# A change to a kernel

A Trainium2 kernel in raw Bass. Each change is traced through the code before it is run; then its result is given, and at the end why.

## The inputs

The reference program's inputs, by name, type and shape:

~~~text
x: float32 [32, 128, 128]
ctx_1024: float32 [32, 128, 128]
mask_BxS2_bf0: bool [32, 128]
g_xattn: float32 [1]
g_ffn: float32 [1]
L0_xattn_Wq: float32 [128, 1024]
L0_xattn_Wk: float32 [128, 1024]
L0_xattn_Wv: float32 [128, 1024]
L0_xattn_Wo: float32 [1024, 128]
L0_xattn_bo: float32 [128]
L0_ffn_W_fc: float32 [512, 128]
L0_ffn_b_fc: float32 [512]
L0_ffn_A_fc: float32 [16, 128]
L0_ffn_B_fc: float32 [512, 16]
L0_ffn_W_proj: float32 [128, 512]
L0_ffn_b_proj: float32 [128]
L0_ffn_A_proj: float32 [16, 512]
L0_ffn_B_proj: float32 [128, 16]
~~~

## The kernel

This version passes the check below.

~~~python
from contextlib import ExitStack
import concourse.bass as bass
import concourse.mybir as mybir
import numpy as np
F32 = mybir.dt.float32
F32R = mybir.dt.float32r
ALU = mybir.AluOpType
ACT = mybir.ActivationFunctionType
AX = mybir.AxisListType
RMAX = bass.bass_isa.ReduceOp.max
P = 128
BATCHES, HEADS, DH = 32, 16, 64
INNER = HEADS * DH
FF, RANK = 512, 16
CHUNKS = FF // P
SCALE = DH ** -0.5
EPS = 1e-5
FMAX = float(np.finfo(np.float32).max)
QMAX = 127.0
LORA_SCALE = 2.0
ROUND = 12582912.0
PAIRS = BATCHES // 2
STEP_HEADS = 8
STEPS = BATCHES * HEADS // STEP_HEADS
BODY = 8
LEAD = 3
JOBS = 14
JOB = ([("turn", 0), ("turn", 1)] + [("u", n) for n in range(4)] + [("v", 0), ("v", 1)]
       + [("u", n) for n in range(4, 8)] + [("v", 2), ("v", 3)])
SLOT_JOBS = [[0, 1, 2, 3], [4, 5, 6], [7, 8, 9], [10, 11, 12, 13]]
SPLITS = [n for n, (kind, _) in enumerate(JOB) if kind != "v"]
NSPLIT = len(SPLITS)
GROUPS = BATCHES // 4
def splits_before(n):
    return sum(m < n for m in SPLITS)
def exists(i, c, end=STEPS, per=BODY):
    return not isinstance(i, int) or 0 <= per * i + c < end
def reused(i, c):
    return not isinstance(i, int) or 2 * i + c >= 2
def build(nc, x, ctx, mask, g_xattn, g_ffn, Wq, Wk, Wv, Wo, bo, W_fc, b_fc, A_fc, B_fc, W_proj,
          b_proj, A_proj, B_proj, out):
    st = ExitStack()
    with st:
        def sb(name, shape, dt=F32):
            return st.enter_context(nc.sbuf_tensor(name, shape, dt))
        def sem(name):
            return st.enter_context(nc.semaphore(name))
        X = sb("X", [P, BATCHES * P])
        C = sb("C", [P, 2, 2 * P])
        maskb = sb("maskb", [P, BATCHES * P], mybir.dt.uint8)
        ident = sb("ident", [P, P])
        causal = sb("causal", [P, P])
        bias = sb("bias", [P, 2, P])
        xn = sb("xn", [P, 2, 2 * P])
        tT_hi = sb("tT_hi", [P, 2, 4 * P], F32R)
        tT_lo = sb("tT_lo", [P, 2, 4 * P], F32R)
        u_hi = sb("u_hi", [P, 2, HEADS, 2 * P], F32R)
        u_lo = sb("u_lo", [P, 2, HEADS, 2 * P], F32R)
        v = sb("v", [P, 2, 2, INNER])
        masked = sb("masked", [P, 2, STEP_HEADS, P])
        prob = sb("prob", [P, 2, STEP_HEADS, P])
        probT = sb("probT", [P, 2, STEP_HEADS, P])
        headT = sb("headT", [P, 2, 4 * P])
        rowmax = sb("rowmax", [P, 2, STEP_HEADS])
        negmax = sb("negmax", [P, 2, STEP_HEADS])
        rowsum = sb("rowsum", [P, 2, STEP_HEADS])
        invsum = sb("invsum", [P, 2, STEP_HEADS])
        stats = sb("stats", [P, 4, 6])
        meanvar = sb("meanvar", [P, 4, 2])
        rstd = sb("rstd", [P, 4])
        power = sb("power", [P, 4])
        M_hi = sb("M_hi", [P, HEADS, P], F32R)
        M_lo = sb("M_lo", [P, HEADS, P], F32R)
        Wv_raw = sb("Wv_raw", [P, INNER])
        Wv_hi = sb("Wv_hi", [P, INNER], F32R)
        Wv_lo = sb("Wv_lo", [P, INNER], F32R)
        Wo_sb = sb("Wo_sb", [P, INNER // P, P])
        gates = sb("gates", [P, 2])
        gbias = sb("gbias", [P, 2, P])
        Wf = sb("Wf", [P, 2, FF])
        Wt = sb("Wt", [P, 2, FF])
        W1_hi = sb("W1_hi", [P, FF], F32R)
        W1_lo = sb("W1_lo", [P, FF], F32R)
        W2T = sb("W2T", [P, CHUNKS, P])
        bfc = sb("bfc", [P, CHUNKS])
        Afc = sb("Afc", [RANK, P])
        Apr = sb("Apr", [RANK, FF])
        Bfc = sb("Bfc", [P, CHUNKS, RANK])
        Bpr = sb("Bpr", [P, RANK])
        BT = sb("BT", [RANK, FF + P])
        wabs = sb("wabs", [P, 6])
        wall = sb("wall", [P, 2])
        wscale = sb("wscale", [P, 4])
        Wq_sb, Wk_sb = (probT[:, n].rearrange("p h j -> p (h j)") for n in range(2))
        WqT, WkT = (prob[:, n] for n in range(2))
        hid = v[:, :].rearrange("p a b (f t) -> p a (b f) t", f=2)
        xn2 = masked[:, :].rearrange("p a (b c) j -> p a b (c j)", b=2)[:, :, 0]
        yout = masked[:, :].rearrange("p a (b c) j -> p a b (c j)", b=2)[:, :, 1]
        x2T_hi = u_hi[:, 0, 0:4].rearrange("p (a b) t -> p a (b t)", a=2)
        x2T_lo = u_lo[:, 0, 0:4].rearrange("p (a b) t -> p a (b t)", a=2)
        S0, S1, T0, T1, J0, J1, OB, YB = (
            st.enter_context(nc.psum_tensor(n, [P, 512], F32))
            for n in ("S0", "S1", "T0", "T1", "J0", "J1", "OB", "YB"))
        score_bank, turn_bank, job_bank = (S0, S1), (T0, T1), (J0, J1)
        (ld_wq, ld_wk, ld_x0, ld_c0, ld_x1, ld_c1, ld_mask, ld_wv, ld_wo, ld_bias, ld_gate, ld_ffn,
         ld_lora) = (sem(n) for n in (
             "ld_wq", "ld_wk", "ld_x0", "ld_c0", "ld_x1", "ld_c1", "ld_mask", "ld_wv", "ld_wo",
             "ld_bias", "ld_gate", "ld_ffn", "ld_lora"))
        (ident_set, consts_set, w_turned, wqT_ready, wkT_ready, m_ready, m_hi_ready, m_lo_ready,
         wv_hi_ready, wv_lo_ready, gates_ready, wo_ready, gbias_ready, bT_turned, bT_ready,
         lora_ready, wprep, wmax_ready, wm_turned, w1_hi_ready, w12_ready) = (sem(n) for n in (
             "ident_set", "consts_set", "w_turned", "wqT_ready", "wkT_ready", "m_ready",
             "m_hi_ready", "m_lo_ready", "wv_hi_ready", "wv_lo_ready", "gates_ready", "wo_ready",
             "gbias_ready", "bT_turned", "bT_ready", "lora_ready", "wprep", "wmax_ready",
             "wm_turned", "w1_hi_ready", "w12_ready"))
        (scores_done, masked_done, negmax_done, exp_done, inv_done, prob_done, turned_done,
         probT0_done, probT1_done, heads_done, headT_done, y_done, x_done, bias_done, job_done,
         job_hi_done, job_lo_done, ln_stats, ln_rstd, ln_done, resid_done) = (sem(n) for n in (
             "scores_done", "masked_done", "negmax_done", "exp_done", "inv_done", "prob_done",
             "turned_done", "probT0_done", "probT1_done", "heads_done", "headT_done", "y_done",
             "x_done", "bias_done", "job_done", "job_hi_done", "job_lo_done", "ln_stats", "ln_rstd",
             "ln_done", "resid_done"))
        (f_stats, f_rstd, f_norm, f_turned, f_hi, f_lo, f_up, f_gelu, f_down, f_out, f_resid,
         stored0, stored1) = (sem(n) for n in (
             "f_stats", "f_rstd", "f_norm", "f_turned", "f_hi", "f_lo", "f_up", "f_gelu", "f_down",
             "f_out", "f_resid", "stored0", "stored1"))
        stored = (stored0, stored1)
        passed = sem("passed")
        block = st.enter_context(nc.Block())
        x_v = x.rearrange("b p d -> p b d")
        c_v = ctx.rearrange("b p d -> p b d")
        out_v = out.rearrange("b p d -> p b d")
        X_b = X[:, :].rearrange("p (b d) -> p b d", d=P)
        FIRST = 4
        @block.sync
        def _(sp):
            sp.dma_start(Wk_sb, Wk).then_inc(ld_wk, 16)
            def load_ctx(i, c):
                if c >= 2:
                    sp.wait_ge(job_done, JOBS * (2 * i + c - 2) + 2)
                sp.dma_start(C[:, c % 2, :].rearrange("p (b d) -> p b d", d=P),
                             c_v[:, bass.ds(4 * i + 2 * c, 2), :]).then_inc((ld_c0, ld_c1)[c % 2], 16)
            load_ctx(0, 0)
            sp.dma_start(maskb[:, :], mask.rearrange("(a b) j -> a (b j)", a=1)
                         .to_broadcast([P, BATCHES * P])).then_inc(ld_mask, 16)
            sp.dma_start(Wo_sb[:, :, :], Wo.rearrange("(q p) d -> p q d", p=P)).then_inc(ld_wo, 16)
            sp.dma_start(Wf[:, 0, :].rearrange("p (c d) -> p c d", d=P),
                         W_fc.rearrange("(c p) d -> p c d", p=P)).then_inc(ld_ffn, 16)
            sp.dma_start(Wf[:, 1, :], W_proj).then_inc(ld_ffn, 16)
            load_ctx(0, 1)
            sp.dma_start(X_b[:, FIRST:BATCHES], x_v[:, FIRST:BATCHES]).then_inc(ld_x1, 16)
            with sp.Fori(0, PAIRS // 2 - 1) as i:
                load_ctx(i, 2)
                load_ctx(i, 3)
            def store(i, c):
                sp.wait_ge(f_out, 2 * i + c + 1)
                sp.dma_start(out_v[:, bass.ds(8 * i + 4 * c, 4), :],
                             yout[:, c % 2].rearrange("p (b d) -> p b d", d=P))\
                    .then_inc(stored[c % 2], 16)
            with sp.Fori(0, GROUPS // 2) as i:
                store(i, 0)
                store(i, 1)
            sp.wait_ge(stored0, 16 * GROUPS // 2)
            sp.wait_ge(stored1, 16 * GROUPS // 2)
        @block.gpsimd
        def _(pool):
            pool.memset(ident[:, :], 0.0).then_inc(ident_set, 1)
            pool.memset(causal[:, :], 0.0).then_inc(consts_set, 1)
            pool.memset(power[:, :], -0.5).then_inc(consts_set, 1)
            pool.wait_ge(ident_set, 1)
            pool.affine_select(out=ident[:, :], in_=ident[:, :], compare_op=ALU.not_equal, fill=1.0,
                               base=0, pattern=[[-1, P]], channel_multiplier=1).then_inc(ident_set, 1)
            pool.wait_ge(consts_set, 1)
            pool.affine_select(out=causal[:, :], in_=causal[:, :], compare_op=ALU.is_ge, fill=-FMAX,
                               base=0, pattern=[[-1, P]], channel_multiplier=1).then_inc(consts_set, 1)
            pool.dma_start(gates[:, 0:1], g_xattn.rearrange("(a b) -> a b", a=1)
                           .to_broadcast([P, 1])).then_inc(ld_gate, 16)
            pool.dma_start(gates[:, 1:2], g_ffn.rearrange("(a b) -> a b", a=1)
                           .to_broadcast([P, 1])).then_inc(ld_gate, 16)
            pool.dma_start(gbias[:, 0, :], bo.rearrange("(a b) -> a b", a=1)
                           .to_broadcast([P, P])).then_inc(ld_bias, 16)
            pool.dma_start(gbias[:, 1, :], b_proj.rearrange("(a b) -> a b", a=1)
                           .to_broadcast([P, P])).then_inc(ld_bias, 16)
            pool.dma_start(Afc[:, :], A_fc).then_inc(ld_lora, 16)
            pool.dma_start(Apr[:, :], A_proj).then_inc(ld_lora, 16)
            pool.dma_start(Bfc[:, :, :], B_fc.rearrange("(c p) r -> p c r", p=P)).then_inc(ld_lora, 16)
            pool.dma_start(Bpr[:, :], B_proj).then_inc(ld_lora, 16)
            with nc.allow_non_contiguous_dma(reason="512 biases, once"):
                pool.dma_start(bfc[:, :], b_fc.rearrange("(c p) -> p c", p=P)).then_inc(ld_lora, 16)
            def pair_rstd(i, c):
                pool.wait_ge(ln_stats, 5 * (2 * i + c) + 5)
                mv = meanvar[:, 2 * (c % 2):2 * (c % 2) + 2, 1]
                pool.tensor_tensor(rstd[:, 2 * (c % 2):2 * (c % 2) + 2], mv, power[:, 0:2], ALU.pow)\
                    .then_inc(ln_rstd, 1)
            def pair_resid(i, c):
                pool.wait_ge(ln_done, 2 * i + c + 1)
                xp = X_b[:, bass.ds(4 * i + 2 * c, 2), :]
                pool.tensor_tensor(xp, xp, gbias[:, 0:1, :].to_broadcast([P, 2, P]), ALU.add)\
                    .then_inc(resid_done, 1)
            def normalise(i, c):
                for g in range(2):
                    pool.wait_ge(inv_done, 16 * i + 2 * c + g + 1)
                    pr = prob[:, c % 2, 4 * g:4 * g + 4, :]
                    pool.tensor_tensor(pr, pr, invsum[:, c % 2, 4 * g:4 * g + 4].unsqueeze(2)
                                       .to_broadcast([P, 4, P]), ALU.mult).then_inc(prob_done, 1)
            def slot(i, c):
                if c % 4 == 3 and exists(i, c // 4 + 2, PAIRS, 2):
                    pair_rstd(i, c // 4 + 2)
                if exists(i, c):
                    normalise(i, c)
                if c % 4 == 3 and exists(i, c // 4 + 2, PAIRS, 2):
                    pair_resid(i, c // 4 + 2)
            pool.wait_ge(consts_set, 3)
            pair_rstd(0, 0)
            pair_rstd(0, 1)
            pool.wait_ge(wprep, 6)
            pool.partition_all_reduce(wall[:, :], wabs[:, 4:6], P, RMAX).then_inc(wmax_ready, 1)
            pool.wait_ge(gbias_ready, 2)
            pair_resid(0, 0)
            pair_resid(0, 1)
            for c in range(LEAD):
                slot(0, c)
            with pool.Fori(0, STEPS // BODY - 1) as i:
                for c in range(LEAD, LEAD + BODY):
                    slot(i, c)
            for c in range(LEAD, BODY):
                slot(STEPS // BODY - 1, c)
            def group_rstd(i, c):
                pool.wait_ge(f_stats, 5 * (2 * i + c) + 5)
                pool.tensor_tensor(rstd[:, :], meanvar[:, :, 1], power[:, :], ALU.pow)\
                    .then_inc(f_rstd, 1)
            def group_resid(i, c):
                pool.wait_ge(f_norm, 2 * i + c + 1)
                xg = X_b[:, bass.ds(8 * i + 4 * c, 4), :]
                pool.tensor_tensor(xg, xg, gbias[:, 1:2, :].to_broadcast([P, 4, P]), ALU.add)\
                    .then_inc(f_resid, 1)
            with pool.Fori(0, GROUPS // 2) as i:
                for c in range(2):
                    group_rstd(i, c)
                    group_resid(i, c)
        @block.scalar
        def _(act):
            act.dma_start(Wq_sb, Wq).then_inc(ld_wq, 16)
            act.dma_start(X_b[:, 0:FIRST], x_v[:, 0:FIRST]).then_inc(ld_x0, 16)
            act.dma_start(Wv_raw[:, :], Wv).then_inc(ld_wv, 16)
            act.wait_ge(ld_gate, 32)
            act.activation(gates[:, :], gates[:, :], ACT.Tanh).then_inc(gates_ready, 1)
            for n in range(2):
                act.wait_ge(w_turned, n + 1)
                act.activation(WqT[:, 4 * n:4 * n + 4, :],
                               score_bank[n][:, :].rearrange("p (c d) -> p c d", d=P), ACT.Copy)\
                    .then_inc(wqT_ready, 1)
            act.wait_ge(ld_wv, 16)
            act.activation(Wv_hi[:, :], Wv_raw[:, :], ACT.Copy).then_inc(wv_hi_ready, 1)
            for n, bank in enumerate((J0, J1, OB, YB)):
                act.wait_ge(m_ready, n + 1)
                h0 = n % 2 + STEP_HEADS * (n // 2)
                act.activation(M_hi[:, h0:h0 + 7:2, :], bank[:, :].rearrange("p (h d) -> p h d", d=P),
                               ACT.Copy).then_inc(m_hi_ready, 1)
            def job_hi(i, c, n):
                kind, which = JOB[n]
                act.wait_ge(job_done, JOBS * (2 * i + c) + n + 1)
                par, bank = c % 2, job_bank[n % 2]
                if kind == "turn":
                    dst, src = tT_hi[:, par, 2 * P * which:2 * P * which + 2 * P], bank[:, 0:2 * P]
                elif kind == "u":
                    dst = u_hi[:, par, 2 * which:2 * which + 2, :]
                    src = bank[:, :].rearrange("p (h t) -> p h t", h=2)
                else:
                    dst = v[:, par, which // 2, 512 * (which % 2):512 * (which % 2) + 512]
                    src = bank[:, :]
                act.activation(dst, src, ACT.Copy).then_inc(job_hi_done, 1)
            def exps(i, c, g):
                act.wait_ge(negmax_done, 16 * i + 2 * c + g + 1)
                if c >= 2:
                    act.wait_ge(turned_done, 16 * i + 2 * (c - 2) + g + 1)
                for h in range(4 * g, 4 * g + 4):
                    e = act.activation(prob[:, c % 2, h, :], masked[:, c % 2, h, :], ACT.Exp,
                                       bias=negmax[:, c % 2, h:h + 1], scale=SCALE,
                                       accum_out=rowsum[:, c % 2, h:h + 1])
                e.then_inc(exp_done, 1)
            def probT_copy(i, c):
                act.wait_ge(turned_done, 16 * i + 2 * c + 1)
                if c >= 2:
                    act.wait_ge(heads_done, 8 * i + c - 1)
                act.activation(probT[:, c % 2, 0:4, :], T0[:, :].rearrange("p (h j) -> p h j", h=4),
                               ACT.Copy).then_inc(probT0_done, 1)
            def slot(i, c):
                jobs = SLOT_JOBS[c % 4] if exists(i, c // 4 + 1, PAIRS, 2) else []
                pn = c // 4 + 1
                if exists(i, c):
                    exps(i, c, 0)
                for n in jobs[0:1]:
                    job_hi(i, pn, n)
                if exists(i, c):
                    exps(i, c, 1)
                for n in jobs[1:2]:
                    job_hi(i, pn, n)
                if exists(i, c - 1):
                    probT_copy(i, c - 1)
                for n in jobs[2:]:
                    job_hi(i, pn, n)
            for n in range(JOBS):
                job_hi(0, 0, n)
            act.wait_ge(wm_turned, 1)
            act.activation(W1_hi[:, :], S0[:, :], ACT.Copy).then_inc(w1_hi_ready, 1)
            for c in range(LEAD):
                slot(0, c)
            with act.Fori(0, STEPS // BODY - 1) as i:
                for c in range(LEAD, LEAD + BODY):
                    slot(i, c)
            for c in range(LEAD, LEAD + BODY):
                slot(STEPS // BODY - 1, c)
            def turned_hi(i, c):
                act.wait_ge(f_turned, 2 * i + c + 1)
                act.activation(x2T_hi[:, c % 2], S0[:, :], ACT.Copy).then_inc(f_hi, 1)
            def gelu(i, c, f):
                act.wait_ge(f_up, 4 * (2 * i + c) + f + 1)
                if c >= 2:
                    act.wait_ge(f_down, 2 * i + c - 1)
                act.activation(hid[:, c % 2, f], turn_bank[f % 2][:, :], ACT.Gelu,
                               bias=bfc[:, f:f + 1]).then_inc(f_gelu, 1)
            def group(i, c):
                for f in range(CHUNKS):
                    if exists(i, c, GROUPS, 2):
                        gelu(i, c, f)
                if exists(i, c + 1, GROUPS, 2):
                    turned_hi(i, c + 1)
            act.wait_ge(ld_lora, 80)
            turned_hi(0, 0)
            group(0, 0)
            group(0, 1)
            with act.Fori(0, GROUPS // 2 - 2) as i:
                group(i, 2)
                group(i, 3)
            for c in (2, 3):
                group(GROUPS // 2 - 2, c)
        @block.vector
        def _(dve):
            def pair_stats(i, c):
                k = 5 * (2 * i + c)
                for r in range(2):
                    dve.bn_stats(stats[:, 2 * (c % 2) + r, :],
                                 X[:, bass.ds((4 * i + 2 * c + r) * P, P)]).then_inc(ln_stats, 1)
                dve.wait_ge(ln_stats, k + 2)
                dve.sem_inc(passed, 1)
                for r in range(2):
                    s = 2 * (c % 2) + r
                    dve.bn_aggr(meanvar[:, s, :], stats[:, s, :]).then_inc(ln_stats, 1)
                dve.wait_ge(ln_stats, k + 4)
                mv = meanvar[:, 2 * (c % 2):2 * (c % 2) + 2, 1]
                dve.tensor_scalar(mv, mv, EPS, None, ALU.add).then_inc(ln_stats, 1)
            def pair_norm(i, c):
                dve.wait_ge(ln_rstd, 2 * i + c + 1)
                for r in range(2):
                    s = 2 * (c % 2) + r
                    n = dve.tensor_scalar(xn[:, c % 2, P * r:P * r + P],
                                          X[:, bass.ds((4 * i + 2 * c + r) * P, P)],
                                          meanvar[:, s, 0:1], rstd[:, s:s + 1],
                                          ALU.subtract, ALU.mult)
                n.then_inc(ln_done, 1)
            def job_lo(i, c, n):
                kind, which = JOB[n]
                if kind == "v":
                    return
                dve.wait_ge(job_hi_done, JOBS * (2 * i + c) + n + 1)
                par, bank = c % 2, job_bank[n % 2]
                if kind == "turn":
                    cut = slice(2 * P * which, 2 * P * which + 2 * P)
                    dst, hi, src = tT_lo[:, par, cut], tT_hi[:, par, cut], bank[:, 0:2 * P]
                else:
                    cut = slice(2 * which, 2 * which + 2)
                    dst, hi = u_lo[:, par, cut, :], u_hi[:, par, cut, :]
                    src = bank[:, :].rearrange("p (h t) -> p h t", h=2)
                dve.tensor_tensor(dst, src, hi.bitcast(F32), ALU.subtract).then_inc(job_lo_done, 1)
            def batch_bias(i, c):
                dve.scalar_tensor_tensor(out=bias[:, c // 2 % 2, :],
                                         in0=maskb[:, bass.ds((4 * i + c // 2) * P, P)], scalar=-FMAX,
                                         in1=causal[:, :], op0=ALU.mult, op1=ALU.min)\
                    .then_inc(bias_done, 1)
            def mask_max(i, c, g):
                if g == 0:
                    dve.wait_ge(bias_done, 4 * i + c // 2 + 1)
                dve.wait_ge(scores_done, 16 * i + 2 * c + g + 1)
                if c >= 2:
                    dve.wait_ge(exp_done, 16 * i + 2 * (c - 2) + g + 1)
                dve.sem_inc(passed, 1)
                for n in range(4):
                    h = 4 * g + n
                    m = dve.tensor_tensor_reduce(masked[:, c % 2, h, :],
                                                 score_bank[g][:, n * P:n * P + P],
                                                 bias[:, c // 2 % 2, :], 1.0, -FMAX, ALU.add, ALU.max,
                                                 rowmax[:, c % 2, h:h + 1])
                m.then_inc(masked_done, 1)
                dve.wait_ge(masked_done, 16 * i + 2 * c + g + 1)
                cut = slice(4 * g, 4 * g + 4)
                dve.tensor_scalar(negmax[:, c % 2, cut], rowmax[:, c % 2, cut], -SCALE, None, ALU.mult)\
                    .then_inc(negmax_done, 1)
            def inverse(i, c, g):
                dve.wait_ge(exp_done, 16 * i + 2 * c + g + 1)
                cut = slice(4 * g, 4 * g + 4)
                dve.reciprocal(invsum[:, c % 2, cut], rowsum[:, c % 2, cut]).then_inc(inv_done, 1)
            def probT_copy(i, c):
                dve.wait_ge(turned_done, 16 * i + 2 * c + 2)
                if c >= 2:
                    dve.wait_ge(heads_done, 8 * i + c - 1)
                dve.tensor_copy(probT[:, c % 2, 4:8, :], T1[:, :].rearrange("p (h j) -> p h j", h=4))\
                    .then_inc(probT1_done, 1)
            def headT_copy(i, c):
                dve.wait_ge(heads_done, 8 * i + c + 1)
                dve.tensor_copy(headT[:, c % 2, :], OB[:, :]).then_inc(headT_done, 1)
            def add_y(i, c):
                dve.wait_ge(y_done, 8 * i + c + 1)
                dve.wait_ge(resid_done, 2 * i + c // 4 + 1)
                xb = X[:, bass.ds((4 * i + c // 2) * P, P)]
                dve.tensor_tensor(xb, YB[:, 0:P], xb, ALU.add).then_inc(x_done, 1)
            def slot(i, c):
                jobs = SLOT_JOBS[c % 4] if exists(i, c // 4 + 1, PAIRS, 2) else []
                pn = c // 4 + 1
                ln = c % 4 == 3 and exists(i, c // 4 + 2, PAIRS, 2)
                if exists(i, c) and c % 2 == 0:
                    batch_bias(i, c)
                if exists(i, c - 2):
                    headT_copy(i, c - 2)
                if exists(i, c):
                    mask_max(i, c, 0)
                if ln:
                    pair_stats(i, c // 4 + 2)
                for n in jobs[0:1]:
                    job_lo(i, pn, n)
                if exists(i, c):
                    mask_max(i, c, 1)
                if exists(i, c - 3) and c % 2 == 0:
                    add_y(i, c - 3)
                for n in jobs[1:2]:
                    job_lo(i, pn, n)
                if exists(i, c):
                    inverse(i, c, 0)
                if exists(i, c - 1):
                    probT_copy(i, c - 1)
                if exists(i, c):
                    inverse(i, c, 1)
                if ln:
                    pair_norm(i, c // 4 + 2)
                for n in jobs[2:]:
                    job_lo(i, pn, n)
            dve.wait_ge(ld_x0, 16)
            pair_stats(0, 0)
            for n in range(2):
                dve.wait_ge(w_turned, n + 3)
                dve.tensor_copy(WkT[:, 4 * n:4 * n + 4, :],
                                turn_bank[n][:, :].rearrange("p (c d) -> p c d", d=P))\
                    .then_inc(wkT_ready, 1)
            pair_norm(0, 0)
            pair_stats(0, 1)
            for n, bank in enumerate((J0, J1, OB, YB)):
                dve.wait_ge(m_hi_ready, n + 1)
                cut = slice(n % 2 + STEP_HEADS * (n // 2), n % 2 + STEP_HEADS * (n // 2) + 7, 2)
                dve.tensor_tensor(M_lo[:, cut, :], bank[:, :].rearrange("p (h d) -> p h d", d=P),
                                  M_hi[:, cut, :].bitcast(F32), ALU.subtract).then_inc(m_lo_ready, 1)
            dve.wait_ge(wv_hi_ready, 1)
            dve.tensor_tensor(Wv_lo[:, :], Wv_raw[:, :], Wv_hi[:, :].bitcast(F32), ALU.subtract)\
                .then_inc(wv_lo_ready, 1)
            pair_norm(0, 1)
            dve.wait_ge(gates_ready, 1)
            dve.wait_ge(ld_bias, 32)
            for n in range(2):
                dve.tensor_scalar(gbias[:, n, :], gbias[:, n, :], gates[:, n:n + 1], None, ALU.mult)\
                    .then_inc(gbias_ready, 1)
            dve.wait_ge(ld_wo, 16)
            dve.tensor_scalar(Wo_sb[:, :, :], Wo_sb[:, :, :], gates[:, 0:1], None, ALU.mult)\
                .then_inc(wo_ready, 1)
            dve.wait_ge(ld_ffn, 32)
            for n in range(2):
                dve.tensor_reduce(wabs[:, n:n + 1], Wf[:, n, :], AX.X, ALU.max).then_inc(wprep, 1)
                dve.tensor_reduce(wabs[:, 2 + n:3 + n], Wf[:, n, :], AX.X, ALU.min).then_inc(wprep, 1)
            dve.wait_ge(wprep, 4)
            for n in range(2):
                dve.scalar_tensor_tensor(out=wabs[:, 4 + n:5 + n], in0=wabs[:, 2 + n:3 + n], scalar=-1.0,
                                         in1=wabs[:, n:n + 1], op0=ALU.mult, op1=ALU.max)\
                    .then_inc(wprep, 1)
            for n in range(JOBS):
                job_lo(0, 0, n)
            dve.wait_ge(bT_turned, 1)
            dve.tensor_copy(BT[:, 0:FF], S0[0:RANK, :]).then_inc(bT_ready, 1)
            dve.tensor_copy(BT[:, FF:FF + P], S1[0:RANK, 0:P]).then_inc(bT_ready, 1)
            dve.wait_ge(wmax_ready, 1)
            dve.tensor_scalar(wscale[:, 0:2], wall[:, :], 1.0 / QMAX, None, ALU.mult).then_inc(wprep, 1)
            dve.wait_ge(wprep, 7)
            dve.reciprocal(wscale[:, 2:4], wscale[:, 0:2]).then_inc(wprep, 1)
            for n in range(2):
                dve.wait_ge(wprep, 8 + 3 * n)
                dve.tensor_scalar(Wt[:, n, :], Wf[:, n, :], wscale[:, 2 + n:3 + n], ROUND,
                                  ALU.mult, ALU.add).then_inc(wprep, 1)
                dve.wait_ge(wprep, 9 + 3 * n)
                dve.tensor_scalar(Wt[:, n, :], Wt[:, n, :], ROUND, QMAX, ALU.subtract, ALU.min)\
                    .then_inc(wprep, 1)
                dve.wait_ge(wprep, 10 + 3 * n)
                dve.tensor_scalar(Wt[:, n, :], Wt[:, n, :], -QMAX - 1, wscale[:, n:n + 1],
                                  ALU.max, ALU.mult).then_inc(wprep, 1)
            dve.wait_ge(lora_ready, 1)
            dve.wait_ge(wprep, 14)
            for n in range(2):
                dve.scalar_tensor_tensor(out=Wt[:, n, :], in0=turn_bank[n][:, :], scalar=LORA_SCALE,
                                         in1=Wt[:, n, :], op0=ALU.mult, op1=ALU.add).then_inc(wprep, 1)
            dve.wait_ge(w1_hi_ready, 1)
            dve.tensor_tensor(W1_lo[:, :], S0[:, :], W1_hi[:, :].bitcast(F32), ALU.subtract)\
                .then_inc(w12_ready, 1)
            dve.tensor_scalar(W2T[:, :, :], S1[:, :].rearrange("p (c d) -> p c d", d=P), gates[:, 1:2],
                              None, ALU.mult).then_inc(w12_ready, 1)
            dve.wait_ge(ld_mask, 16)
            dve.wait_ge(consts_set, 3)
            for c in range(LEAD):
                slot(0, c)
            dve.wait_ge(ld_x1, 16)
            with dve.Fori(0, STEPS // BODY - 1) as i:
                for c in range(LEAD, LEAD + BODY):
                    slot(i, c)
            for c in range(LEAD, LEAD + BODY):
                slot(STEPS // BODY - 1, c)
            def group_stats(i, c):
                k = 5 * (2 * i + c)
                for b in range(4):
                    s = dve.bn_stats(stats[:, b, :], X[:, bass.ds((8 * i + 4 * c + b) * P, P)])
                    s.then_inc(f_stats, 1) if b in (1, 3) else None
                dve.wait_ge(f_stats, k + 2)
                dve.sem_inc(passed, 1)
                for b in range(4):
                    s = dve.bn_aggr(meanvar[:, b, :], stats[:, b, :])
                    s.then_inc(f_stats, 1) if b in (1, 3) else None
                dve.wait_ge(f_stats, k + 4)
                dve.tensor_scalar(meanvar[:, :, 1], meanvar[:, :, 1], EPS, None, ALU.add)\
                    .then_inc(f_stats, 1)
            def group_norm(i, c):
                dve.wait_ge(f_rstd, 2 * i + c + 1)
                if c >= 2:
                    dve.wait_ge(f_turned, 2 * i + c - 1)
                for b in range(4):
                    n = dve.tensor_scalar(xn2[:, c % 2, b * P:b * P + P],
                                          X[:, bass.ds((8 * i + 4 * c + b) * P, P)],
                                          meanvar[:, b, 0:1], rstd[:, b:b + 1],
                                          ALU.subtract, ALU.mult)
                n.then_inc(f_norm, 1)
            def turned_lo(i, c):
                dve.wait_ge(f_hi, 2 * i + c + 1)
                dve.tensor_tensor(x2T_lo[:, c % 2], S0[:, :], x2T_hi[:, c % 2].bitcast(F32),
                                  ALU.subtract).then_inc(f_lo, 1)
            def group_out(i, c):
                dve.wait_ge(f_down, 2 * i + c + 1)
                dve.wait_ge(f_resid, 2 * i + c + 1)
                if reused(i, c):
                    dve.wait_ge(stored[c % 2], 16 * (i + c // 2))
                dve.tensor_tensor(yout[:, c % 2], job_bank[c % 2][:, :],
                                  X[:, bass.ds((8 * i + 4 * c) * P, 4 * P)], ALU.add)\
                    .then_inc(f_out, 1)
            def group(i, c):
                if exists(i, c - 1, GROUPS, 2):
                    group_out(i, c - 1)
                if exists(i, c + 1, GROUPS, 2):
                    turned_lo(i, c + 1)
                if exists(i, c + 2, GROUPS, 2):
                    group_stats(i, c + 2)
                    group_norm(i, c + 2)
            dve.wait_ge(x_done, BATCHES)
            group_stats(0, 0)
            group_norm(0, 0)
            group_stats(0, 1)
            group_norm(0, 1)
            turned_lo(0, 0)
            group(0, 0)
            group(0, 1)
            with dve.Fori(0, GROUPS // 2 - 2) as i:
                group(i, 2)
                group(i, 3)
            for c in (2, 3, 4):
                group(GROUPS // 2 - 2, c)
        @block.tensor
        def _(pe):
            def split3(dst, w_hi, w_lo, m_hi, m_lo):
                pe.matmul(dst, w_hi, m_hi, start=True, stop=False)
                pe.matmul(dst, w_hi, m_lo, start=False, stop=False)
                return pe.matmul(dst, w_lo, m_hi, start=False, stop=True)
            pe.wait_ge(ident_set, 2)
            for w, loaded, banks in ((Wq_sb, ld_wq, score_bank), (Wk_sb, ld_wk, turn_bank)):
                pe.wait_ge(loaded, 16)
                for n in range(2):
                    for c in range(4):
                        t = pe.transpose(banks[n][:, c * P:c * P + P],
                                         w[:, (4 * n + c) * P:(4 * n + c + 1) * P], ident[:, :])
                    t.then_inc(w_turned, 1)
            pe.wait_ge(wqT_ready, 2)
            pe.wait_ge(wkT_ready, 2)
            for n, bank in enumerate((J0, J1, OB, YB)):
                rows = slice(DH * (n % 2), DH * (n % 2) + DH)
                for k in range(4):
                    ch = 4 * (n // 2) + k
                    m = pe.matmul(bank[:, k * P:k * P + P], WkT[rows, ch, :], WqT[rows, ch, :],
                                  start=True, stop=True)
                m.then_inc(m_ready, 1)
            def job(i, c, n):
                kind, which = JOB[n]
                par, bank = c % 2, job_bank[n % 2]
                pair = 2 * i + c
                if n >= 2 or c >= 1:
                    last = JOBS * pair + n - 2
                    pe.wait_ge(job_hi_done, last + 1)
                    if n >= 2 and JOB[n - 2][0] != "v":
                        pe.wait_ge(job_lo_done, NSPLIT * pair + splits_before(n - 1))
                if kind == "turn":
                    if which == 0:
                        pe.wait_ge(ln_done, pair + 1)
                    else:
                        pe.wait_ge((ld_c0, ld_c1)[par], 16 * (i + c // 2 + 1))
                    for r in range(2):
                        m = pe.transpose(bank[:, r * P:r * P + P],
                                         (xn, C)[which][:, par, r * P:r * P + P], ident[:, :])
                elif kind == "u":
                    pe.wait_ge(job_lo_done, NSPLIT * pair + 2)
                    for r in range(2):
                        h = 2 * which + r
                        m = split3(bank[:, 256 * r:256 * r + 256], M_hi[:, h, :], M_lo[:, h, :],
                                   tT_hi[:, par, 2 * P:4 * P], tT_lo[:, par, 2 * P:4 * P])
                else:
                    cols = slice(512 * (which % 2), 512 * (which % 2) + 512)
                    keys = slice((2 + which // 2) * P, (3 + which // 2) * P)
                    m = split3(bank[:, :], tT_hi[:, par, keys], tT_lo[:, par, keys],
                               Wv_hi[:, cols], Wv_lo[:, cols])
                m.then_inc(job_done, 1)
            def scores(i, c):
                r, half = c // 2 % 2, c % 2
                par = c // 4 % 2
                pair = 2 * i + c // 4
                pe.wait_ge(job_lo_done, NSPLIT * pair + (10 if half else 6))
                for g in range(2):
                    if c >= 1:
                        pe.wait_ge(masked_done, 16 * i + 2 * (c - 1) + g + 1)
                    hs = slice(8 * half + 4 * g, 8 * half + 4 * g + 4)
                    split3(score_bank[g][:, :].rearrange("p (h j) -> p h j", h=4),
                           tT_hi[:, par, r * P:r * P + P], tT_lo[:, par, r * P:r * P + P],
                           u_hi[:, par, hs, r * P:r * P + P], u_lo[:, par, hs, r * P:r * P + P])\
                        .then_inc(scores_done, 1)
            def turn(i, c):
                for g in range(2):
                    pe.wait_ge(prob_done, 16 * i + 2 * c + g + 1)
                    if c >= 1:
                        pe.wait_ge((probT0_done, probT1_done)[g], 8 * i + c)
                    for n in range(4):
                        t = pe.transpose(turn_bank[g][:, n * P:n * P + P],
                                         prob[:, c % 2, 4 * g + n, :], ident[:, :])
                    t.then_inc(turned_done, 1)
            def attend(i, c):
                par, r, half = c // 4 % 2, c // 2 % 2, c % 2
                pe.wait_ge(job_hi_done, JOBS * (2 * i + c // 4) + (14 if r else 8))
                if c >= 1:
                    pe.wait_ge(headT_done, 8 * i + c)
                pe.wait_ge(probT0_done, 8 * i + c + 1)
                for h in range(STEP_HEADS):
                    if h == 4:
                        pe.wait_ge(probT1_done, 8 * i + c + 1)
                    rows = slice(DH * (h % 2), DH * (h % 2) + DH)
                    col = (8 * half + h) * DH
                    m = pe.matmul(OB[rows, h // 2 * P:h // 2 * P + P], v[:, par, r, col:col + DH],
                                  probT[:, c % 2, h, :], start=True, stop=True)
                m.then_inc(heads_done, 1)
            def project(i, c):
                half = c % 2
                if half == 0 and c >= 2:
                    pe.wait_ge(x_done, 4 * i + c // 2)
                pe.wait_ge(headT_done, 8 * i + c + 1)
                for q in range(4):
                    m = pe.matmul(YB[:, 0:P], headT[:, c % 2, q * P:q * P + P],
                                  Wo_sb[:, 4 * half + q, :], start=(half == 0 and q == 0),
                                  stop=(half == 1 and q == 3))
                m.then_inc(y_done, 1)
            def slot(i, c):
                jobs = SLOT_JOBS[c % 4] if exists(i, c // 4 + 1, PAIRS, 2) else []
                pn = c // 4 + 1
                if exists(i, c):
                    scores(i, c)
                for n in jobs[0:2]:
                    job(i, pn, n)
                if exists(i, c - 1):
                    turn(i, c - 1)
                for n in jobs[2:3]:
                    job(i, pn, n)
                if exists(i, c - 1):
                    attend(i, c - 1)
                for n in jobs[3:]:
                    job(i, pn, n)
                if exists(i, c - 2):
                    project(i, c - 2)
            pe.wait_ge(m_lo_ready, 4)
            pe.wait_ge(wv_lo_ready, 1)
            for n in range(JOBS):
                job(0, 0, n)
            pe.wait_ge(ld_lora, 80)
            for c in range(CHUNKS):
                pe.transpose(S0[0:RANK, c * P:c * P + P], Bfc[:, c, :], ident[:, :])
            pe.transpose(S1[0:RANK, 0:P], Bpr[:, :], ident[:, :]).then_inc(bT_turned, 1)
            pe.wait_ge(bT_ready, 2)
            for c in range(CHUNKS):
                pe.matmul(T0[:, c * P:c * P + P], BT[:, c * P:c * P + P], Afc[:, :],
                          start=True, stop=True)
            pe.matmul(T1[:, :], BT[:, FF:FF + P], Apr[:, :], start=True, stop=True)\
                .then_inc(lora_ready, 1)
            pe.wait_ge(wprep, 16)
            for n in range(2):
                for c in range(CHUNKS):
                    t = pe.transpose(score_bank[n][:, c * P:c * P + P], Wt[:, n, c * P:c * P + P],
                                     ident[:, :])
            t.then_inc(wm_turned, 1)
            pe.wait_ge(w12_ready, 2)
            pe.wait_ge(wo_ready, 1)
            for c in range(LEAD):
                slot(0, c)
            with pe.Fori(0, STEPS // BODY - 1) as i:
                for c in range(LEAD, LEAD + BODY):
                    slot(i, c)
            for c in range(LEAD, LEAD + BODY):
                slot(STEPS // BODY - 1, c)
            def turn_x(i, c):
                pe.wait_ge(f_norm, 2 * i + c + 1)
                if c >= 1:
                    pe.wait_ge(f_lo, 2 * i + c)
                for b in range(4):
                    t = pe.transpose(S0[:, b * P:b * P + P], xn2[:, c % 2, b * P:b * P + P],
                                     ident[:, :])
                t.then_inc(f_turned, 1)
            def up(i, c, f):
                pe.wait_ge(f_lo, 2 * i + c + 1)
                if c >= 1 or f >= 2:
                    pe.wait_ge(f_gelu, 4 * (2 * i + c) + f - 1)
                split3(turn_bank[f % 2][:, :], W1_hi[:, f * P:f * P + P], W1_lo[:, f * P:f * P + P],
                       x2T_hi[:, c % 2], x2T_lo[:, c % 2]).then_inc(f_up, 1)
            def down(i, c, t):
                pe.wait_ge(f_gelu, 4 * (2 * i + c) + 4)
                if reused(i, c):
                    pe.wait_ge(f_out, 2 * i + c - 1)
                for f in range(CHUNKS):
                    m = pe.matmul(job_bank[c % 2][:, t * P:t * P + P],
                                  hid[:, c % 2, f, t * P:t * P + P], W2T[:, f, :],
                                  start=(f == 0), stop=(f == CHUNKS - 1))
                if t == 3:
                    m.then_inc(f_down, 1)
            def group(i, c):
                for f in range(CHUNKS):
                    if exists(i, c, GROUPS, 2):
                        up(i, c, f)
                    if exists(i, c - 1, GROUPS, 2):
                        down(i, c - 1, f)
                if exists(i, c + 1, GROUPS, 2):
                    turn_x(i, c + 1)
            turn_x(0, 0)
            group(0, 0)
            group(0, 1)
            with pe.Fori(0, GROUPS // 2 - 2) as i:
                group(i, 2)
                group(i, 3)
            for c in (2, 3, 4):
                group(GROUPS // 2 - 2, c)
_INS = ["x", "ctx_1024", "mask_BxS2_bf0", "g_xattn", "g_ffn", "L0_xattn_Wq", "L0_xattn_Wk",
        "L0_xattn_Wv", "L0_xattn_Wo", "L0_xattn_bo", "L0_ffn_W_fc", "L0_ffn_b_fc", "L0_ffn_A_fc",
        "L0_ffn_B_fc", "L0_ffn_W_proj", "L0_ffn_b_proj", "L0_ffn_A_proj", "L0_ffn_B_proj"]
def kernel(**inputs):
    import concourse.bacc as bacc
    from concourse.bass_utils import run_bass_kernel_spmd
    nc = bacc.Bacc("TRN2", target_bir_lowering=False, num_devices=1)
    arrays, args = {}, []
    for name in _INS:
        a = np.ascontiguousarray(inputs[name])
        arrays[f"in_{name}"] = a
        args.append(nc.dram_tensor(f"in_{name}", a.shape, mybir.dt.from_np(a.dtype),
                                   kind="ExternalInput").ap())
    args.append(nc.dram_tensor("out", (BATCHES, P, P), F32, kind="ExternalOutput").ap())
    build(nc, *args)
    r = run_bass_kernel_spmd(nc, [arrays], core_ids=[0])
    return r.results[0]["out"]
~~~

## The check

Each version is built for the chip and then run in the instruction-level simulator with its race detector on. The run must end, and the outputs must be finite and agree with the reference within bounds. A version can fail by a data race, a semaphore race, a deadlock, NaN or inf, wrong values, a read of memory that it has not written, or a refusal by the build. The simulator fills memory that was never written with NaN and refuses most reads of bytes that still belong to an earlier tile. The race detector takes semaphore waits and drains, with what follows from them, as order. Queue order serves between TensorE's matmuls and transposes, except in the row-tile case below; on another engine it does not order a compute instruction's write after an earlier compute instruction's read, whatever the distance. It also counts as data races, when nothing orders them, two engines on one PSUM bank and 32-partition quadrant, reads included; two matmuls from different row tiles of one tiling mode into one bank and quadrant; and two Pool instructions in which different Q7 cores both read or both write the same 16 partitions, the cores being counted from each operand's start partition. A wait on an engine's compute instruction covers its earlier compute instructions. Most reads of SBUF or PSUM bytes last written under another tensor's name are refused, padding included.

## Change 1, to the kernel above

~~~diff
--- before.py
+++ after.py
@@ -25,8 +25,8 @@
 BODY = 8
 LEAD = 3
 JOBS = 14
-JOB = ([("turn", 0), ("turn", 1)] + [("u", n) for n in range(4)] + [("v", 0), ("v", 1)]
-       + [("u", n) for n in range(4, 8)] + [("v", 2), ("v", 3)])
+JOB = [("turn", 0), ("turn", 1), ("u", 0), ("v", 0), ("u", 1), ("u", 2), ("v", 1),
+       ("u", 3), ("u", 4), ("v", 2), ("u", 5), ("u", 6), ("u", 7), ("v", 3)]
 SLOT_JOBS = [[0, 1, 2, 3], [4, 5, 6], [7, 8, 9], [10, 11, 12, 13]]
 SPLITS = [n for n, (kind, _) in enumerate(JOB) if kind != "v"]
 NSPLIT = len(SPLITS)
@@ -35,8 +35,6 @@
     return sum(m < n for m in SPLITS)
 def exists(i, c, end=STEPS, per=BODY):
     return not isinstance(i, int) or 0 <= per * i + c < end
-def reused(i, c):
-    return not isinstance(i, int) or 2 * i + c >= 2
 def build(nc, x, ctx, mask, g_xattn, g_ffn, Wq, Wk, Wv, Wo, bo, W_fc, b_fc, A_fc, B_fc, W_proj,
           b_proj, A_proj, B_proj, out):
     st = ExitStack()
@@ -197,17 +195,18 @@
                 xp = X_b[:, bass.ds(4 * i + 2 * c, 2), :]
                 pool.tensor_tensor(xp, xp, gbias[:, 0:1, :].to_broadcast([P, 2, P]), ALU.add)\
                     .then_inc(resid_done, 1)
-            def normalise(i, c):
-                for g in range(2):
-                    pool.wait_ge(inv_done, 16 * i + 2 * c + g + 1)
-                    pr = prob[:, c % 2, 4 * g:4 * g + 4, :]
-                    pool.tensor_tensor(pr, pr, invsum[:, c % 2, 4 * g:4 * g + 4].unsqueeze(2)
-                                       .to_broadcast([P, 4, P]), ALU.mult).then_inc(prob_done, 1)
+            def normalise(i, c, g):
+                pool.wait_ge(inv_done, 16 * i + 2 * c + g + 1)
+                pr = prob[:, c % 2, 4 * g:4 * g + 4, :]
+                pool.tensor_tensor(pr, pr, invsum[:, c % 2, 4 * g:4 * g + 4].unsqueeze(2)
+                                   .to_broadcast([P, 4, P]), ALU.mult).then_inc(prob_done, 1)
             def slot(i, c):
+                if exists(i, c - 1):
+                    normalise(i, c - 1, 1)
                 if c % 4 == 3 and exists(i, c // 4 + 2, PAIRS, 2):
                     pair_rstd(i, c // 4 + 2)
                 if exists(i, c):
-                    normalise(i, c)
+                    normalise(i, c, 0)
                 if c % 4 == 3 and exists(i, c // 4 + 2, PAIRS, 2):
                     pair_resid(i, c // 4 + 2)
             pool.wait_ge(consts_set, 3)
@@ -223,7 +222,7 @@
             with pool.Fori(0, STEPS // BODY - 1) as i:
                 for c in range(LEAD, LEAD + BODY):
                     slot(i, c)
-            for c in range(LEAD, BODY):
+            for c in range(LEAD, BODY + 1):
                 slot(STEPS // BODY - 1, c)
             def group_rstd(i, c):
                 pool.wait_ge(f_stats, 5 * (2 * i + c) + 5)
@@ -288,16 +287,14 @@
             def slot(i, c):
                 jobs = SLOT_JOBS[c % 4] if exists(i, c // 4 + 1, PAIRS, 2) else []
                 pn = c // 4 + 1
-                if exists(i, c):
-                    exps(i, c, 0)
-                for n in jobs[0:1]:
-                    job_hi(i, pn, n)
-                if exists(i, c):
-                    exps(i, c, 1)
-                for n in jobs[1:2]:
+                if exists(i, c - 1):
+                    exps(i, c - 1, 1)
+                for n in jobs[0:2]:
                     job_hi(i, pn, n)
                 if exists(i, c - 1):
                     probT_copy(i, c - 1)
+                if exists(i, c):
+                    exps(i, c, 0)
                 for n in jobs[2:]:
                     job_hi(i, pn, n)
             for n in range(JOBS):
@@ -328,13 +325,12 @@
                     turned_hi(i, c + 1)
             act.wait_ge(ld_lora, 80)
             turned_hi(0, 0)
-            group(0, 0)
-            group(0, 1)
+            for c in range(3):
+                group(0, c)
             with act.Fori(0, GROUPS // 2 - 2) as i:
-                group(i, 2)
                 group(i, 3)
-            for c in (2, 3):
-                group(GROUPS // 2 - 2, c)
+                group(i, 4)
+            group(GROUPS // 2 - 2, 3)
         @block.vector
         def _(dve):
             def pair_stats(i, c):
@@ -420,30 +416,31 @@
                 ln = c % 4 == 3 and exists(i, c // 4 + 2, PAIRS, 2)
                 if exists(i, c) and c % 2 == 0:
                     batch_bias(i, c)
+                if c >= 1 and exists(i, (c - 1) // 4 + 1, PAIRS, 2):
+                    for n in SLOT_JOBS[(c - 1) % 4][2:]:
+                        job_lo(i, (c - 1) // 4 + 1, n)
+                if exists(i, c):
+                    mask_max(i, c, 0)
+                if exists(i, c - 1):
+                    inverse(i, c - 1, 1)
+                if exists(i, c):
+                    mask_max(i, c, 1)
+                for n in jobs[0:1]:
+                    job_lo(i, pn, n)
                 if exists(i, c - 2):
                     headT_copy(i, c - 2)
-                if exists(i, c):
-                    mask_max(i, c, 0)
+                if exists(i, c - 1):
+                    probT_copy(i, c - 1)
+                for n in jobs[1:2]:
+                    job_lo(i, pn, n)
+                if exists(i, c - 3) and c % 2 == 0:
+                    add_y(i, c - 3)
                 if ln:
                     pair_stats(i, c // 4 + 2)
-                for n in jobs[0:1]:
-                    job_lo(i, pn, n)
-                if exists(i, c):
-                    mask_max(i, c, 1)
-                if exists(i, c - 3) and c % 2 == 0:
-                    add_y(i, c - 3)
-                for n in jobs[1:2]:
-                    job_lo(i, pn, n)
                 if exists(i, c):
                     inverse(i, c, 0)
-                if exists(i, c - 1):
-                    probT_copy(i, c - 1)
-                if exists(i, c):
-                    inverse(i, c, 1)
                 if ln:
                     pair_norm(i, c // 4 + 2)
-                for n in jobs[2:]:
-                    job_lo(i, pn, n)
             dve.wait_ge(ld_x0, 16)
             pair_stats(0, 0)
             for n in range(2):
@@ -548,32 +545,30 @@
             def group_out(i, c):
                 dve.wait_ge(f_down, 2 * i + c + 1)
                 dve.wait_ge(f_resid, 2 * i + c + 1)
-                if reused(i, c):
+                if c >= 2:
                     dve.wait_ge(stored[c % 2], 16 * (i + c // 2))
                 dve.tensor_tensor(yout[:, c % 2], job_bank[c % 2][:, :],
                                   X[:, bass.ds((8 * i + 4 * c) * P, 4 * P)], ALU.add)\
                     .then_inc(f_out, 1)
             def group(i, c):
+                if exists(i, c + 1, GROUPS, 2):
+                    group_stats(i, c + 1)
+                    group_norm(i, c + 1)
                 if exists(i, c - 1, GROUPS, 2):
                     group_out(i, c - 1)
                 if exists(i, c + 1, GROUPS, 2):
                     turned_lo(i, c + 1)
-                if exists(i, c + 2, GROUPS, 2):
-                    group_stats(i, c + 2)
-                    group_norm(i, c + 2)
             dve.wait_ge(x_done, BATCHES)
             group_stats(0, 0)
             group_norm(0, 0)
-            group_stats(0, 1)
-            group_norm(0, 1)
             turned_lo(0, 0)
-            group(0, 0)
-            group(0, 1)
+            for c in range(3):
+                group(0, c)
             with dve.Fori(0, GROUPS // 2 - 2) as i:
-                group(i, 2)
                 group(i, 3)
-            for c in (2, 3, 4):
-                group(GROUPS // 2 - 2, c)
+                group(i, 4)
+            group(GROUPS // 2 - 2, 3)
+            group(GROUPS // 2 - 2, 4)
         @block.tensor
         def _(pe):
             def split3(dst, w_hi, w_lo, m_hi, m_lo):
@@ -630,7 +625,8 @@
                 r, half = c // 2 % 2, c % 2
                 par = c // 4 % 2
                 pair = 2 * i + c // 4
-                pe.wait_ge(job_lo_done, NSPLIT * pair + (10 if half else 6))
+                pe.wait_ge(job_lo_done,
+                           NSPLIT * pair + splits_before(JOB.index(("u", 4 * half + 3)) + 1))
                 for g in range(2):
                     if c >= 1:
                         pe.wait_ge(masked_done, 16 * i + 2 * (c - 1) + g + 1)
@@ -650,7 +646,7 @@
                     t.then_inc(turned_done, 1)
             def attend(i, c):
                 par, r, half = c // 4 % 2, c // 2 % 2, c % 2
-                pe.wait_ge(job_hi_done, JOBS * (2 * i + c // 4) + (14 if r else 8))
+                pe.wait_ge(job_hi_done, JOBS * (2 * i + c // 4) + JOB.index(("v", 2 * r + 1)) + 1)
                 if c >= 1:
                     pe.wait_ge(headT_done, 8 * i + c)
                 pe.wait_ge(probT0_done, 8 * i + c + 1)
@@ -734,7 +730,7 @@
                        x2T_hi[:, c % 2], x2T_lo[:, c % 2]).then_inc(f_up, 1)
             def down(i, c, t):
                 pe.wait_ge(f_gelu, 4 * (2 * i + c) + 4)
-                if reused(i, c):
+                if c >= 2:
                     pe.wait_ge(f_out, 2 * i + c - 1)
                 for f in range(CHUNKS):
                     m = pe.matmul(job_bank[c % 2][:, t * P:t * P + P],
@@ -751,13 +747,13 @@
                 if exists(i, c + 1, GROUPS, 2):
                     turn_x(i, c + 1)
             turn_x(0, 0)
-            group(0, 0)
-            group(0, 1)
+            for c in range(3):
+                group(0, c)
             with pe.Fori(0, GROUPS // 2 - 2) as i:
-                group(i, 2)
                 group(i, 3)
-            for c in (2, 3, 4):
-                group(GROUPS // 2 - 2, c)
+                group(i, 4)
+            group(GROUPS // 2 - 2, 3)
+            group(GROUPS // 2 - 2, 4)
 _INS = ["x", "ctx_1024", "mask_BxS2_bf0", "g_xattn", "g_ffn", "L0_xattn_Wq", "L0_xattn_Wk",
         "L0_xattn_Wv", "L0_xattn_Wo", "L0_xattn_bo", "L0_ffn_W_fc", "L0_ffn_b_fc", "L0_ffn_A_fc",
         "L0_ffn_B_fc", "L0_ffn_W_proj", "L0_ffn_b_proj", "L0_ffn_A_proj", "L0_ffn_B_proj"]
~~~

### Trace

1. Hunks in order.
- JOB is reordered to 0 turn0, 1 turn1, 2 u0, 3 v0, 4 u1, 5 u2, 6 v1, 7 u3, 8 u4, 9 v2, 10 u5, 11 u6, 12 u7, 13 v3. This touches J0/J1 parity, u, v and the job semaphores.
- `reused` is removed. Its two callers now test `c >= 2` (`stored`, `f_out`).
- Pool `normalise` is split by g, with g=1 moved one slot later (prob, invsum, `prob_done`). The epilogue gains slot c=8.
- ACT moves `exps(c-1, 1)` to the next slot.
- The ACT, DVE and PE FFN loops are peeled as groups 0..2, then (i,3),(i,4), then the tail.
- The DVE slot is reordered. `job_lo` of `jobs[2:]` slips to the start of the next slot, and headT_copy, pair_stats and inverse move.
- The DVE FFN group computes stats/norm for c+1 instead of c+2 (stats, meanvar, rstd, xn2).
- `scores` and `attend` derive their counts from JOB.

2. Derived counts. SPLITS is now 0,1,2,4,5,7,8,10,11,12, so NSPLIT = 10. For scores, u3 is index 7 and `splits_before(8)` = 6; u7 is index 12 and gives 10. These equal the old constants. For attend, v1 at index 6 gives 7 and v3 at index 13 gives 14. v0 (3) and v2 (9) come before them, so the counts cover their data.

3. Does `exps(c-1, 1)` deadlock or lose an order? It waits for negmax of (c-1,1), issued by DVE in slot c-1, and for `turned_done` of (c-3,1), issued by PE in slot c-2. DVE `inverse(c-1, 1)` in slot c follows `mask_max(c, 0)`, which needs `exp_done` of (c-2,0) and scores(c). Pool then normalises (c-1,1), and PE turns c-1 after its first two jobs. Those two jobs need only `job_hi` and earlier lows. No cycle appears. The prob, rowsum and invsum slots are reused only behind `turned_done` of c-2, which follows `prob_done` and `inv_done`. The tail c=8 in Pool and ACT covers step 63, g=1. Closed.

4. Job waits inside one pair. Job n waits `job_hi_done` for n-2 and, when JOB[n-2] is split, `job_lo_done` of `splits_before(n - 1)`. Job 4 waits for low 2, which DVE issues at the start of its slot 1. Job 12 waits for low 10, job 13 for low 11 (count 9). Job 2 waits for lows 0 and 1; DVE issues low 1 after `probT_copy(c-1)`, and PE issues turn(c-1) before job 2. All progress, and each bank is protected within the pair.

5. Job waits across a pair boundary. For n < 2 the code is:
`if n >= 2 or c >= 1:` then `pe.wait_ge(job_hi_done, last + 1)`, and the low wait sits under `if n >= 2 and JOB[n - 2][0] != "v":`.
So for the reuse of its bank, job 0 of a later pair waits only for the high copy of the previous pair's job 12. In the old order job 12 was v2 and job 13 was v3, and `job_lo` returns at once for "v". Now job 12 is u7 on J0, and its `job_lo` reads `bank[:, :]` of J0. Job 13 is v3, so J1 is unaffected. Does some other wait order PE's job 0 after DVE's low 12?

6. Pair 0 to pair 1. `job_lo(0, 0, 12)` is in the DVE prologue before the BT copies, and PE waits `bT_ready` 2 after its jobs. A wait on a DVE compute instruction covers its earlier compute instructions. Closed for this boundary.

7. Pair 1 to pair 2, with i=0. DVE slot 3 does lows 10 and 11, then pair_stats(2) and pair_norm(2), which brings `ln_done` to 3. Low 12 of pair 1 comes only in DVE slot 4, from `SLOT_JOBS[(c - 1) % 4][2:]`.
PE in slot 3 issues jobs 10 to 13 and project(1); job 13 waits `job_lo_done` 10+9 = 19, excluding u7's 20th. PE in slot 4 issues scores(4), waiting for `job_lo_done` 10+6 = 16 and `masked_done` 7 and 8, which are mask_max(3, ·) in DVE slot 3. Then comes job(0,2,0): `job_hi_done` >= 14*2-1 = 27, met by ACT's high copy of job 12, and `ln_done` >= 3, met in DVE slot 3. It transposes xn into J0[:, 0:256].
None of these waits names an instruction at or after DVE's low 12. ACT's high copy 12 precedes low 12 and does not depend on it. Earlier PE waits (headT_done, probT1_done for slot 3 work) are also on DVE slot 3 instructions.

8. Could the reverse order hold, with low 12 before the transpose through PE program flow? DVE's low 12 waits only `job_hi_done` 14+12+1 = 27. PE's transpose waits for that same value and for older events. The two are therefore unordered: PE writes J0 while DVE `tensor_tensor` reads J0 and produces u_lo for heads 14 and 15. The Trainium skill's PSUM page also makes a TensorE write and a VectorE read of one bank × quadrant at once a collision, whatever the columns. The same gap recurs at later pair boundaries. The race follows from absent order, not from a particular timing.

9. FFN groups. GROUPS//2-2 = 2: groups 0,1,2, then (0,3),(0,4),(1,3),(1,4) = 3..6, then 7 and, for PE and DVE, 8. `down` and `group_out` first reach c=2 in group 3, and only groups 0 and 1 skip the reuse wait, which is right. `stored` waits 16*(i+1) for c=2 and 3, matching i+1 earlier stores of that parity. The largest X block is (1,5): 8+20+3 = 31, in range.

10. FFN norm. norm(c+1) needs `f_turned` = c, meaning turn_x(c-1), issued in PE group(c-2). turn_x(c+1) ends PE group(c), after norm at the start of DVE group(c). meanvar is rewritten after the `f_stats` k+2 wait, which covers the earlier norm; rstd is rewritten by Pool after `f_stats` k+5. x2T is rewritten after `f_turned`, behind up(c-1) on PE. No cycle and no gap there.

11. v written earlier: v0 of pair pn goes to v[par,0] after PE job 3, which stands after attend(c-1) in slot 0; pair pn-2's readers of r=0 are past. Closed.

12. Weighing. The one fault is the missing low-copy wait at a pair boundary, now that a split job occupies index 12. It is certain as an unordered pair, first met at slot 4 with J0. Stale or overwritten u_lo could also change values, but the detector should report the unordered write and read first. The forecast is a data race on J0 between PE's turn job and DVE's `job_lo` of u7.

Verdict before the run: it fails with a data race (chance of passing: 3 in 100).

### Result

The version failed with a data race.

~~~text
PsumBankConflict: PSUM bank conflict (core 0): PE WRITE(J0) and the earlier DVE READ(J0) both use PSUM bank 4, partitions 0-31, and nothing orders them: the earlier instruction is DVE instruction #158 and engine PE is only synchronized with DVE instructions through #156.
Prior Instruction I-1277 : DVE TensorTensor wait:S[job_hi_done]>=R[DVE_tmp_1274] out=[dt.float32r@u_lo_set+7680:[[8192, 128], [1, 512]]] in=[dt.float32@J0_set:[[512, 128], [1, 512]], dt.float32@u_hi_set+7680:[[8192, 128], [1, 512]]] op=AluOpType.subtract  update:S[job_lo_done]++1
Current Instruction I-2542 :  PE Matmult wait:S[ln_done]>=R[PE_tmp_2539] out=[dt.float32@J0_set:[[512, 128], [1, 128]]] in=[dt.float32@ident_set:[[128, 128], [1, 128]], dt.float32@xn_set:[[512, 128], [1, 128]]] start_tensor_calc=True stop_tensor_calc=True is_transpose=True tile_size=(128, 128) tile_position=(0, 0) 
~~~

## Trying a fix

Steps 5, 7 and 8 found it. Offset 7680 of `u_lo` is 4096 + 14 * 256: pair 1's u7, DVE #158. PE's transpose from `xn` into J0 is pair 2's job 0, ordered only through #156. The guard `n >= 2 and` omits the needed low-copy wait.

~~~diff
--- before.py
+++ after.py
@@ -600,5 +600,5 @@
                     last = JOBS * pair + n - 2
                     pe.wait_ge(job_hi_done, last + 1)
-                    if n >= 2 and JOB[n - 2][0] != "v":
+                    if JOB[n - 2][0] != "v":
                         pe.wait_ge(job_lo_done, NSPLIT * pair + splits_before(n - 1))
                 if kind == "turn":
~~~

At n = 0, `JOB[-2]` is u7 and `splits_before(-1)` is 0, so PE waits for `NSPLIT * pair`, every low copy of earlier pairs. At n = 1, `JOB[-1]` is v3 and adds nothing. DVE issues low 12 at the start of its slot, before `mask_max`, needing only a high copy from the previous slot, so no cycle arises. The remaining risk is a fault elsewhere in the reordered slots that this one hid. Chance of passing: 88 in 100.

The patched version passed the check.

The run confirms that the missing wait was the fault reported and shows no second one behind it; the patched version was not run on a chip. The patch cures the fault: job 0 of each later pair now follows u7's low copy. It gives up the overlap of that transpose with the copy and keeps the whole reordering. Job 1 needs no such wait, and no other place needs mending.

## Why change 1 failed

The rule is in the check and in the Trainium skill's PSUM page: a TensorE write and a VectorE read of one bank and quadrant must be ordered. Before the change the last two jobs were v jobs, whose `job_lo` returns at once. u6's and u7's low copies stood two places earlier, covered by the waits of jobs 12 and 13. A chip would be exposed to `PSUM_COLLISION` or a wrong `u_lo`.

The trace in hindsight. Steps 5 and 7 decided the case, and they hold: the missing low-copy wait, and its first exposure between pairs 1 and 2. Step 3 says too much with "need only": in slots where `c % 4` is 0 the first two jobs are a pair's turn jobs, which also wait for `ln_done` and for `ld_c0` or `ld_c1`. DVE's `pair_norm` in the slot before and the sync queue's load meet these, so its conclusion that no cycle appears stands.

Step 6's ordering through `bT_ready` agrees with the conflict appearing first at the next boundary. The patched version keeps the same JOB order, delayed copies and FFN peeling, and its pass agrees with steps 3, 9, 10 and 11 under this check. Step 12's stale or overwritten `u_lo` was not seen as a value error, since the run ended with the race.

To carry over. When a job list over alternating PSUM banks is reordered or a reader is moved later, recompute which kinds occupy the last two indices. Check that the next round's first two jobs are ordered, directly or through other waits, after every reader of those banks, not only after the first copy.
